# Decoder layer with self-attention, cross-attention and a routed gated feed-forward

A Trainium2 kernel in raw Bass, and a series of changes to it. Each change is traced through the code, then its result is given.

The kernel runs one decoder layer with a hand-written instruction queue per engine, ordered by named semaphores. Its first phase steps through STEPS = 4 * 32 = 128 pairs of head group and sequence: PE computes scores and mixes values from fp16 high and low parts, ScalarE takes exponentials, VectorE takes maxima and remainders, and Pool scales the probabilities. In the lines printed, the sync queue issues every DMA, the transposes of split and p_split among them. Output tiles of 128 rows are added to residuals in the three slots of xr and stored to x1, with xr0-xr2 and st0-st2 counting the loads and stores. The second phase reads x1 in six groups of five sequences and a last group of two for cross-attention and the feed-forward, with its weights split through stage_b.

## The inputs

The reference program's inputs, by name, type and shape:

~~~text
x: float32 [32, 100, 512]
ctx_512: float32 [32, 361, 128]
L0_attn_wq: float32 [512, 16, 128]
L0_attn_wk: float32 [512, 16, 128]
L0_attn_wv: float32 [512, 16, 128]
L0_attn_wo: float32 [16, 128, 512]
L0_attn_q_scale: float32 [128]
L0_attn_k_scale: float32 [128]
L0_xattn_Wq: float32 [512, 512]
L0_xattn_Wkv_expand: float32 [1024, 128]
L0_xattn_Wout: float32 [512, 512]
L0_ffn_Wg: float32 [1408, 512]
L0_ffn_Wu: float32 [1408, 512]
L0_ffn_Wd: float32 [512, 1408]
L0_ffn_Wr: float32 [8, 512]
L0_ffn_Ag: float32 [8, 16, 512]
L0_ffn_Bg: float32 [8, 1408, 16]
L0_ffn_Au: float32 [8, 16, 512]
L0_ffn_Bu: float32 [8, 1408, 16]
L0_ffn_Ad: float32 [8, 16, 1408]
L0_ffn_Bd: float32 [8, 512, 16]
~~~

## The kernel

This version passes the check below. Parts that the changes do not touch are left out, as marked.

~~~python
from contextlib import ExitStack
import numpy as np
import concourse.bass as bass
from concourse import mybir
ALU = mybir.AluOpType
ACT = mybir.ActivationFunctionType
AX = mybir.AxisListType
F32 = mybir.dt.float32
F16 = mybir.dt.float16
BF16 = mybir.dt.bfloat16
P = 128
S = 100
E = 512
KC = E // P
H = 16
D = 128
HG = 4
NHG = H // HG
GB = 5
TILES = 25
AHEAD = 4
SLOTS = 4
P_SCALE = 1024.0
ROWS = 112
ORING = 512
X_SCALE = 16.0
W_SCALE = 64.0
V_SCALE = 8.0
F = 1408
FC = F // P
NE = 8
R = 16
L = 128
CD = E // H
CV_SCALE = 32.0
H_SCALE = 8.0
LORA = 2.0
MEM = 53208
def tiles_of(nb):
    n = -(-nb * S // P)
    assert nb * S % n == 0
    return n, nb * S // n
def first_use(u):
    hg, t = divmod(u, TILES)
    return hg * 32 + max(0, -(-(t * P - (S - 1)) // S))
def projected_at(n):
    return [u for u in range(NHG * TILES) if first_use(u) - AHEAD == n]
def projected_step(u):
    return first_use(u) - AHEAD
def valued_at(n):
    return [u for u in range(NHG * TILES) if first_use(u) - 1 == n]
def summed_at(n):
    return [hg * TILES + t for hg in range(NHG) for t in range(TILES)
            if hg * 32 + (t * P + P - 1) // S + 2 == n]
def ring_runs(start, count, ring):
    at = start % ring
    first = min(count, ring - at)
    return [(0, at, first)] + ([(first, 0, count - first)] if first < count else [])
def decoder_layer(nc, x, wq, wk, wv, wo, q_scale, k_scale, ctxT_in, cwq, cwkv_in, cwo, wg, wu, wd,
                  ag, au, ad, bg, bu, bd, wr, x1, out):
    NB = x.shape[0] // S
    FULL, REST = NB // GB, NB % GB
    NT, TM = tiles_of(GB)
    GS = GB * S
    STEPS, ALL = NHG * NB, NHG * TILES
    assert NB * S == TILES * P and NB == 32
    with ExitStack() as ctx:
        def sb(name, shape, dt):
            return ctx.enter_context(nc.sbuf_tensor(name, shape, dt))
        def sem(name):
            return ctx.enter_context(nc.semaphore(name))
        mem = sb("mem", [P, MEM], F32)
        class Cut:
            def __init__(self, at):
                self.at = at
# ... lines 76 to 93 left out
        def weights_a():
            return (cut([KC, 3, HG * D], F16), cut([KC, 3, HG * D], F16), cut([HG, E], F16),
                    cut([HG, E], F16))
# ... lines 97 to 188 left out
        ss = cut([2, 2 * HG])
        ms = cut([2, 2 * HG])
        rr = cut([2, 2 * HG])
        mx = cut([HG])
        den = cut([HG])
        rden = cut([HG])
        ps = ctx.enter_context(nc.psum_tensor("ps", [P, 8, 512], F32))
        ps_v, ps_s, ps_w, ps_o = (ps[:, b, :] for b in range(4, 8))
        names = ("ident0 ident half scales qks wld0 wld1 whi wlo xin0 xin1 xin2 bst mv var rstd xn lnT xhi "
                 "xlo qp kp sqq sqk ss ms rr qf khi klo qhi qlo qkT0 qkT1 vp ve vb0 vb1 s mx exp den rden "
                 "norm phi plo pz pT0 pT1 vlo o ohi olo w xr0 xr1 xr2 add st0 st1 st2")
        s = {n: sem("s_" + n) for n in names.split()}
        names = ("wld0 wld1 whi wlo wkv mask rank y yn_in ctx out bst mv var rstd yn lnT lnhi lnlo "
                 "qp qpe ck cke v ve sc mx sub exp den rden norm pT pTe pv ohi olo w x2 "
                 "rl top rexp chain spread mT mTe a am ahi alo base gb sg0 ub lora gs us sgs "
                 "h hhi hlo ad dt dsum dhi dlo yp add moved")
        c = {n: sem("c_" + n) for n in names.split()}
        block = ctx.enter_context(nc.Block())
        FIRST_STEP = projected_step(0) - 4
        def turned_tile(n):
            return [u for u in projected_at(n + 1) if u < TILES]
        def normed_tile(n):
            return [u for u in projected_at(n + 2) if u < TILES]
        def loaded_tile(n):
            return [u for u in projected_at(n + 4) if u < TILES]
        UNITS = []
# ... lines 215 to 217 left out
        def bank(kind, u):
            return ps[:, UNITS.index((kind, u)) % 4, :]
        def bank_before(kind, u):
            i = UNITS.index((kind, u))
            return UNITS[i - 4] if i >= 4 else None
        def split_step(piece):
            hg, m = divmod(piece, 4)
            return (-5, -5, -2, 0)[m] if hg == 0 else (hg - 1) * NB + 6 * (m + 1)
        def load_step(piece):
            return ((FIRST_STEP, FIRST_STEP, -4, -2)[piece] if piece < 4
                    else max(split_step(piece - 2) + 1, split_step(piece) - 4))
        def pieces_split(n):
            return [k for k in range(4 * NHG) if split_step(k) == n]
        def pieces_loaded(n):
            return [k for k in range(4 * NHG) if load_step(k) == n]
        def turn_slots(u):
            return [u % SLOTS] + ([SLOTS] if u % SLOTS == 0 and u % TILES else [])
        def turned(u):
            return 16 * sum(len(turn_slots(k)) for k in range(u % 2, u + 1, 2))
# ... lines 237 to 243 left out
        def placed(u):
            return 16 * sum(len(value_runs(k)) for k in range(u % 2, u + 1, 2))
        def stored(w):
            return 16 * (w // 3 + 1)
        B_SPLIT = [98, 100, 102, 104, 106, 108, 110, 112, 114, 116, 118, 124, 126]
        B_ROWS, B_STATS, B_NORM = 111, 120, 122
        def slot_b(n):
            return 1 if n < len(B_SPLIT) else n % 2
        def fills_b(n):
            return sum(slot_b(k) == slot_b(n) for k in range(n + 1))
        def before_b(n):
            return max([k for k in range(n) if slot_b(k) == slot_b(n)], default=-1)
        def b_pieces_split(n):
            return [k for k, at in enumerate(B_SPLIT) if at == n]
        def b_pieces_loaded(n):
            return [k for k, at in enumerate(B_SPLIT) if at - 1 == n]
        def over_groups(eng, group):
            with eng.Fori(0, FULL - 1) as g:
                group(g, GB, GB)
            group(FULL - 1, GB, REST)
            if REST:
                group(FULL, REST, 0)
        LN_STATS_CHUNK, LN_ROWS_CHUNK = FC - 5, FC - 4
        OUT_PIECES = NT * (FC + 1)
        OUT_AT, OUT_AFTER = {}, (6, 6)
# ... lines 269 to 272 left out
        def out_tiles_at(b, nb, last_nb):
            done = [sum(map(sum, OUT_AT[nb][:n])) // (FC + 1) for n in (max(b - 1, 0), b)]
            return range(*done) if last_nb else range(0)
        QP_BANKS = (0, 1, 4, 5)
        def early_tiles(nb):
            nt, tm = tiles_of(nb)
            return [t for t in range(nt) if -(-(t + 1) * tm // S) <= nb - 1]
        w_src = [w.rearrange("(c p) n -> p c n", p=P) for w in (wq, wk, wv)]
        wo_src = wo.rearrange("(h d) n -> d h n", d=D)
        def piece_src(k):
            hg, m = divmod(k, 4)
            return (w_src[m][:, :, hg * 512:(hg + 1) * 512] if m < 3
                    else wo_src[:, hg * HG:(hg + 1) * HG, :])
# ... lines 286 to 291 left out
        B_PIECES = []
        def flat(ap):
            return ap if len(ap.shape) == 2 else ap.rearrange("p a b -> p (a b)")
        def add_piece(src, chunks, width, *parts):
            B_PIECES.append((src, chunks, width, parts))
        def add_pieces(hi, lo, src, chunks, width):
            step = max(1, 2048 // width)
            src = src.rearrange("(c p) n -> p c n", p=P)
# ... lines 300 to 319 left out
        B_FIRST = 6
        B_IN_A = len(B_SPLIT)
        def beside_first(b):
            return range(len(B_PIECES))[B_IN_A + 2 * b:B_IN_A + 2 * b + 2]
        LINKS = 18
        @block.sync
        def _(sp):
            def rows_of(dram, t0, nb):
                nt, tm = tiles_of(nb)
                return dram[bass.ds(t0, nt * tm), :].rearrange("(t p) e -> p t e", p=tm)
            def keys_of(b0, nb, skip=0):
                return ctxT_in[skip:, :, 0:S][bass.ds(b0, nb), :, :].rearrange("b l k -> l b k")
            def load_rows(buffer, src, nb, signal):
                nt, tm = tiles_of(nb)
                sp.dma_start(buffer[0:tm, 0:nt, :], src).then_inc(c[signal], 16)
            def load_keys(src, nb):
                sp.dma_start(ctxT[:, 0:nb * S].rearrange("l (b k) -> l b k", b=nb),
                             src).then_inc(c["ctx"], 16)
            def load_piece_b(n):
                src, chunks, width, _ = B_PIECES[n]
                if before_b(n) >= 0:
                    sp.wait_ge(c["wlo"], before_b(n) + 1)
                sp.dma_start(stage_b[:, slot_b(n), 0:chunks * width].rearrange(
                    "p (c n) -> p c n", c=chunks), src).then_inc(c[f"wld{slot_b(n)}"], 16)
            def load_piece(k):
                if k >= 2:
                    sp.wait_ge(s["wlo"], k - 1)
                sp.dma_start(stages[:, k % 2, :, :], piece_src(k)).then_inc(s[f"wld{k % 2}"], 16)
            def load_x(u):
                if u >= 3:
                    sp.wait_ge(s["lnT"], u - 2)
                sp.dma_start(xin[:, u % 3, :], x[u * P:(u + 1) * P, :]).then_inc(s[f"xin{u % 3}"], 16)
            def load_residual(w):
                t = w % TILES
                if w >= 3:
                    sp.wait_ge(s[f"st{w % 3}"], stored(w - 3))
                if w >= TILES:
                    sp.wait_ge(s[f"st{(w - TILES) % 3}"], stored(w - TILES))
                src = x if w < TILES else x1
                sp.dma_start(xr[:, w % 3, :], src[t * P:(t + 1) * P, :]).then_inc(s[f"xr{w % 3}"], 16)
            def store_sum(w):
                t = w % TILES
                sp.wait_ge(s["add"], w + 1)
                sp.dma_start(x1[t * P:(t + 1) * P, :], xr[:, w % 3, :]).then_inc(s[f"st{w % 3}"], 16)
            def turn_tile(u):
                if u >= SLOTS:
                    hg, t = divmod(u - SLOTS, TILES)
                    sp.wait_ge(s["s"], hg * NB + (t * P + P - 1) // S + 1)
                if u >= 2:
                    sp.wait_ge(s[f"qkT{u % 2}"], turned(u - 2))
                sp.wait_ge(s["klo"], u + 1)
                sp.wait_ge(s["qlo"], u + 1)
                for slot in turn_slots(u):
                    sp.dma_start_transpose(qkT[:, :, slot * P:(slot + 1) * P], split[:, u % 2, :]
                                           ).then_inc(s[f"qkT{u % 2}"], 16)
            def place_values(u):
                sp.wait_ge(s["vlo"], u + 1)
                if u >= 2:
                    sp.wait_ge(s[f"vb{u % 2}"], placed(u - 2))
                for n, row, to, count in value_runs(u):
                    if n >= 3:
                        sp.wait_ge(s["o"], n - 2)
                    sp.dma_start(v[to:to + count, n % 3, :, :], vt[row:row + count, u % 2, :, :]
                                 ).then_inc(s[f"vb{u % 2}"], 16)
            def turn_probs(n):
                sp.wait_ge(s["plo"], n + 1)
                if n >= 2:
                    sp.wait_ge(s["o"], n - 1)
                sp.dma_start_transpose(pT[:, n % 2, :, :],
                                       p_split[0:ROWS, n % 2, :, :, :].rearrange("p a h k -> p (a h k)")
                                       ).then_inc(s[f"pT{n % 2}"], 16)
            for n in range(FIRST_STEP, STEPS + 3):
                for u in valued_at(n - 1):
                    place_values(u)
                for w in summed_at(n - 1):
                    store_sum(w)
                    if w + 2 < ALL:
                        load_residual(w + 2)
                if n == -3:
                    load_residual(0)
                    load_residual(1)
                for u in loaded_tile(n):
                    load_x(u)
                for k in pieces_loaded(n):
                    load_piece(k)
                if n == FIRST_STEP + 1:
                    for m, scale in enumerate((q_scale, k_scale)):
                        sp.dma_start(qf[:, m, :], scale.rearrange("d o -> o d").to_broadcast([P, D])
                                     ).then_inc(s["scales"], 16)
                for k in b_pieces_loaded(n):
# ... lines 410 to 413 left out
                if n == B_ROWS:
                    sp.wait_ge(s["wlo"], 4 * NHG)
                    for w in range(3 * TILES, 3 * TILES + NT):
                        sp.wait_ge(s[f"st{w % 3}"], stored(w))
                    load_rows(yn, rows_of(x1, 0, GB), GB, "yn_in")
                    load_keys(keys_of(0, GB), GB)
# ... lines 420 to 423 left out
            def layer(g, nb, nxt):
# ... lines 425 to 427 left out
                if nxt:
                    ahead, keys = rows_of(x1[GS:, :], t0, nxt), keys_of(b0, nxt, GB)
                    sp.wait_ge(c["v"], g * GB + nb)
                    load_keys(keys, nxt)
                    sp.wait_ge(c["moved"], g + 1)
                    sp.wait_ge(c["yn"], g * 2 * NT + 2 * nt)
                    load_rows(yn, ahead, nxt, "yn_in")
                    sp.wait_ge(c["lnT"], (g + 1) * 2 * NT + tiles_of(nxt)[0])
                    load_rows(yn, ahead, nxt, "y")
                sp.wait_ge(c["add"], g * NT + nt)
                b0 = sp.snap(g * GB) if nxt == GB else g * GB
                sp.dma_start(rows_of(out, b0 * S, nb), y[0:tm, 0:nt, :]).then_inc(c["out"], 16)
            for n in range(B_IN_A, len(B_PIECES)):
                load_piece_b(n)
            sp.wait_ge(c["lnT"], NT)
            load_rows(yn, rows_of(x1, 0, GB), GB, "y")
            for w in range(ALL - 3, ALL):
                sp.wait_ge(s[f"st{w % 3}"], stored(w))
            over_groups(sp, layer)
            sp.wait_ge(c["out"], 16 * (FULL + (REST > 0)))
        @block.gpsimd
        def _(pool):
# ... lines 450 to 465 left out
            def ln_power(u):
                pool.wait_ge(s["var"], u + 1)
                pool.tensor_tensor(rstd[:, u % 2:u % 2 + 1], var[:, :], half[:, 0:1],
                                   ALU.pow).then_inc(s["rstd"], 1)
            def rms_power(u):
                pool.wait_ge(s["ms"], u + 1)
                pool.tensor_tensor(rr[:, u % 2, :], ms[:, u % 2, :], half[:, 0:2 * HG],
                                   ALU.pow).then_inc(s["rr"], 1)
            def norm(n):
                pool.wait_ge(s["rden"], n + 1)
                pool.tensor_tensor(probs[0:S, :, :], probs[0:S, :, :],
                                   rden[0:S, :].unsqueeze(2).to_broadcast([S, HG, S]),
                                   ALU.mult).then_inc(s["norm"], 1)
            def probs_lo(n):
                pool.wait_ge(s["phi"], n + 1)
                pool.tensor_tensor(p_split[0:S, n % 2, 1, :, 0:S], probs[0:S, :, :],
                                   p_split[0:S, n % 2, 0, :, 0:S], ALU.subtract).then_inc(s["plo"], 1)
            def power(a, b, tm, count):
                pool.wait_ge(c["var"], count)
                pool.tensor_tensor(stats[3][0:tm, a:b], stats[2][0:tm, a:b], half[0:tm, a:b],
                                   ALU.pow).then_inc(c["rstd"], 1)
            pool.memset(p_split[:, :, :, :, :], 0.0).then_inc(s["pz"], 1)
            for n in range(FIRST_STEP, STEPS):
                for u in projected_at(n - 1):
                    rms_power(u)
                for u in normed_tile(n):
                    ln_power(u)
                if 0 <= n + 1 < STEPS:
                    norm(n + 1)
                    probs_lo(n + 1)
                if n == B_STATS:
                    power(0, NT, TM, 1)
            pool.wait_ge(s["wlo"], 4 * NHG)
            for e in range(NE):
                pool.memset(rank[:, :, e:e + 1], float(NE - e)).then_inc(c["rank"], 1)
            def layer(g, nb, nxt):
                gs = nb * S
                for j in range(FC):
                    for i in range(3):
                        if i == 0:
# ... lines 506 to 520 left out
            def cross_attention(g, nb, last_nb):
                nt, tm = tiles_of(nb)
                for b in range(nb):
                    for i in range(4):
                        pool.wait_ge(c["rden"], g * 4 * GB + 4 * b + i + 1)
                        pool.tensor_tensor(cprobs[0:S, i, :, :], cprobs[0:S, i, :, :],
                                           crden[0:S, i, :].unsqueeze(2).to_broadcast([S, HG, S]),
                                           ALU.mult).then_inc(c["norm"], 1)
                for t in range(nt):
                    power(t, t + 1, tm, g * (NT + 1) + t + 2)
                if last_nb:
                    pool.wait_ge(c["out"], g * 16)
                pool.wait_ge(c["x2"], g * NT + nt)
                pool.tensor_tensor(y[0:tm, 0:nt, :], yn[0:tm, 0:nt, :],
                                   one[0:tm, :].unsqueeze(2).to_broadcast([tm, nt, E]),
                                   ALU.mult).then_inc(c["moved"], 1)
            cross_attention(0, GB, 0)
            over_groups(pool, layer)
        @block.scalar
        def _(act):
            def split_hi(k):
                act.wait_ge(s[f"wld{k % 2}"], 16 * (k // 2 + 1))
                if k >= 8:
                    act.wait_ge(s["w"], TILES * (k // 4 - 1))
                act.activation(piece(k, True), stages[:, k % 2, :, :], ACT.Copy,
                               scale=W_SCALE).then_inc(s["whi"], 1)
            def split_b_hi(n):
# ... lines 548 to 553 left out
                elif n < 11:
                    act.wait_ge(s["vp"], 3 * TILES + F // P)
                    act.wait_ge(s["kp"], 3 * TILES + F // P)
                elif n < 15:
                    act.wait_ge(s["vp"], 3 * TILES + 2 * F // P)
                    act.wait_ge(s["kp"], 3 * TILES + 2 * F // P)
                elif n == 15:
                    act.wait_ge(s["vp"], ALL)
                    act.wait_ge(s["kp"], ALL)
                else:
                    act.wait_ge(s["w"], ALL)
                for hi, _, a, b in parts:
                    src = stage_b[:, slot_b(n), a:b]
# ... lines 567 to 570 left out
            def rows_hi(u):
                act.wait_ge(s["lnT"], u + 1)
                act.activation(xT_hi[:, :, u * P:(u + 1) * P],
                               bank("rows", u).rearrange("p (c t) -> p c t", c=KC),
                               ACT.Copy).then_inc(s["xhi"], 1)
            def squares(u):
                for m, kind in enumerate(("q", "k")):
                    act.wait_ge(s[kind + "p"], u + 1)
                    if u or m:
                        act.wait_ge(s["ss"], 2 * u + m)
                    act.activation(sq[:, :, :], bank(kind, u).rearrange("p (h d) -> p h d", d=D),
                                   ACT.Square).then_inc(s["sq" + kind], 1)
            def split_qk(u):
                part = split[:, u % 2, :].rearrange("p (m a h d) -> p m a h d", m=2, a=2, h=HG)
                act.wait_ge(s["rr"], u + 1)
                if u >= 2:
                    act.wait_ge(s[f"qkT{u % 2}"], turned(u - 2))
                for h in range(HG):
                    act.activation(part[:, 1, 0, h, :], bank("k", u)[:, h * D:(h + 1) * D], ACT.Copy,
                                   scale=rr[:, u % 2, HG + h:HG + h + 1]).then_inc(s["khi"], 1)
                act.wait_ge(s["qf"], u + 1)
                act.activation(part[:, 0, 0, :, :], qf[:, :, :], ACT.Copy).then_inc(s["qhi"], 1)
            def exponentials(n):
                act.wait_ge(s["mx"], n + 1)
                if n:
                    act.wait_ge(s["plo"], n)
                for h in range(HG):
                    op = act.activation(probs[0:S, h, :], ps_s[0:S, h * S:(h + 1) * S], ACT.Exp,
                                        bias=mx[0:S, h:h + 1], accum_out=den[0:S, h:h + 1])
                op.then_inc(s["exp"], 1)
            def probs_hi(n):
                act.wait_ge(s["norm"], n + 1)
                if n == 0:
                    act.wait_ge(s["pz"], 1)
                if n >= 2:
                    act.wait_ge(s[f"pT{n % 2}"], 16 * (n // 2))
                act.activation(p_split[0:S, n % 2, 0, :, 0:S], probs[0:S, :, :],
                               ACT.Copy).then_inc(s["phi"], 1)
            def take_v(u):
                act.wait_ge(s["vp"], u + 1)
                if u >= 2:
                    act.wait_ge(s[f"vb{u % 2}"], placed(u - 2))
                act.activation(vt[:, u % 2, 0, :], ps_v[:, :], ACT.Copy,
                               scale=V_SCALE / (X_SCALE * W_SCALE)).then_inc(s["ve"], 1)
            def take_o_hi(n):
                act.wait_ge(s["o"], n + 1)
                old = n * S + S - 1 - ORING
                if old >= 0:
                    act.wait_ge(s["w"], old // P + 1)
                for col, at, count in ring_runs(n * S, S, ORING):
                    op = act.activation(oT_hi[:, :, at:at + count],
                                        ps_o[:, 0:HG * S].rearrange("p (h t) -> p h t", h=HG)
                                        [:, :, col:col + count], ACT.Copy, scale=1 / P_SCALE)
                op.then_inc(s["ohi"], 1)
            for n in range(FIRST_STEP, STEPS + 2):
                if 0 <= n - 2 < STEPS:
                    take_o_hi(n - 2)
                if 0 <= n + 1 < STEPS:
                    exponentials(n + 1)
                for u in valued_at(n):
                    take_v(u)
                for u in turned_tile(n):
                    rows_hi(u)
                for u in projected_at(n - 1):
                    split_qk(u)
                if 0 <= n + 1 < STEPS:
# ... lines 637 to 643 left out
            def row_hi(count, t, tm, bank):
                act.wait_ge(c["lnT"], count + t + 1)
                act.activation(yT_hi[:, :, t * tm:(t + 1) * tm],
                               ps[:, bank, 0:KC * tm].rearrange("p (c t) -> p c t", c=KC),
                               ACT.Copy).then_inc(c["lnhi"], 1)
            def cross_attention(g, nb, last_nb):
                nt, tm = tiles_of(nb)
                gs = nb * S
                for t in range(nt):
                    row_hi(g * 2 * NT, t, tm, t % 2)
                for b in range(nb):
                    act.wait_ge(c["v"], g * GB + b + 1)
                    act.activation(cv[0:S, b, :], ps[0:S, 2 + b % 2, :], ACT.Copy,
                                   scale=CV_SCALE).then_inc(c["ve"], 1)
                if last_nb:
                    act.wait_ge(c["dsum"], g)
                    act.activation(d_hi[:, 0:last_nb * S], tmp[:, 0, 0:last_nb * S],
                                   ACT.Copy).then_inc(c["dhi"], 1)
                for m in range(KC):
                    act.wait_ge(c["qp"], g * KC + m + 1)
                    act.activation(qpT[:, m, 0:gs], ps[:, QP_BANKS[m], 0:gs], ACT.Copy,
                                   scale=float(CD) ** -0.5 / (X_SCALE * W_SCALE)
                                   ).then_inc(c["qpe"], 1)
                for b in range(nb + 1):
                    for i in range(4):
                        if b:
                            r = 4 * (b - 1) + i
                            act.wait_ge(c["pT"], g * 4 * GB + r + 1)
                            if b >= 2:
                                act.wait_ge(c["pv"], g * 4 * GB + 4 * (b - 1))
                            act.activation(cpT[0:S, i, :, :],
                                           ps[0:S, 4 + i % 2, 0:HG * S].rearrange(
                                               "p (h t) -> p h t", h=HG),
                                           ACT.Copy).then_inc(c["pTe"], 1)
                        if b < nb:
                            act.wait_ge(c["sub"], g * 4 * GB + 4 * b + i + 1)
                            act.activation(cprobs[0:S, i, :, :], cprobs[0:S, i, :, :],
                                           ACT.Exp).then_inc(c["exp"], 1)
                    for n in (beside_first(b) if not last_nb else []):
                        split_b_hi(n)
                    if b:
                        act.wait_ge(c["pv"], g * 4 * GB + 4 * b)
                        act.activation(coT_hi[:, :, (b - 1) * S:b * S],
                                       ps[:, 6, 0:KC * S].rearrange("p (c t) -> p c t", c=KC),
                                       ACT.Copy).then_inc(c["ohi"], 1)
                for t in range(nt):
                    row_hi(g * 2 * NT + nt, t, tm, t)
# ... lines 691 to 741 left out
        def _(dve):
            def split_lo(k):
                dve.wait_ge(s["whi"], k + 1)
                dve.scalar_tensor_tensor(out=piece(k, False), in0=stages[:, k % 2, :, :],
                                         scalar=W_SCALE, in1=piece(k, True),
                                         op0=ALU.mult, op1=ALU.subtract).then_inc(s["wlo"], 1)
# ... lines 748 to 772 left out
            def rows_lo(u):
                dve.wait_ge(s["xhi"], u + 1)
                dve.tensor_tensor(xT_lo[:, :, u * P:(u + 1) * P],
                                  bank("rows", u).rearrange("p (c t) -> p c t", c=KC),
                                  xT_hi[:, :, u * P:(u + 1) * P],
                                  ALU.subtract).then_inc(s["xlo"], 1)
            def sum_squares(u, m):
                i = u % 2
                dve.wait_ge(s["sq" + "qk"[m]], u + 1)
                dve.tensor_reduce(ss[:, i, m * HG:(m + 1) * HG], sq[:, :, :], AX.X,
                                  ALU.add).then_inc(s["ss"], 1)
            def mean_square(u):
                i = u % 2
                dve.wait_ge(s["ss"], 2 * u + 2)
                dve.tensor_scalar(ms[:, i, :], ss[:, i, :], 1.0 / D,
                                  1e-6 * (X_SCALE * W_SCALE) ** 2, ALU.mult,
                                  ALU.add).then_inc(s["ms"], 1)
            def scale_q(u):
                dve.wait_ge(s["rr"], u + 1)
                for h in range(HG):
                    op = dve.scalar_tensor_tensor(out=qf[:, h, :], in0=bank("q", u)[:, h * D:(h + 1) * D],
                                                  scalar=rr[:, u % 2, h:h + 1], in1=qks[:, :],
                                                  op0=ALU.mult, op1=ALU.mult)
                op.then_inc(s["qf"], 1)
            def split_qk(u):
                part = split[:, u % 2, :].rearrange("p (m a h d) -> p m a h d", m=2, a=2, h=HG)
                dve.wait_ge(s["khi"], HG * (u + 1))
                for h in range(HG):
                    op = dve.scalar_tensor_tensor(out=part[:, 1, 1, h, :],
                                                  in0=bank("k", u)[:, h * D:(h + 1) * D],
                                                  scalar=rr[:, u % 2, HG + h:HG + h + 1],
                                                  in1=part[:, 1, 0, h, :],
                                                  op0=ALU.mult, op1=ALU.subtract)
                op.then_inc(s["klo"], 1)
                dve.wait_ge(s["qhi"], u + 1)
                dve.tensor_tensor(part[:, 0, 1, :, :], qf[:, :, :], part[:, 0, 0, :, :],
                                  ALU.subtract).then_inc(s["qlo"], 1)
            def largest_scores(n):
                dve.wait_ge(s["s"], n + 1)
                dve.tensor_reduce(mx[0:S, :], ps_s[0:S, 0:HG * S].rearrange("p (h t) -> p h t", h=HG),
                                  AX.X, ALU.max, negate=True).then_inc(s["mx"], 1)
            def inverse_sum(n):
                dve.wait_ge(s["exp"], n + 1)
                dve.tensor_scalar(den[0:S, :], den[0:S, :], 1 / P_SCALE, None,
                                  ALU.mult).then_inc(s["den"], 1)
                if n:
                    dve.wait_ge(s["norm"], n)
                dve.wait_ge(s["den"], n + 1)
                dve.reciprocal(rden[0:S, :], den[0:S, :]).then_inc(s["rden"], 1)
            def take_o_lo(n):
                dve.wait_ge(s["ohi"], n + 1)
                for col, at, count in ring_runs(n * S, S, ORING):
                    op = dve.scalar_tensor_tensor(
                        out=oT_lo[:, :, at:at + count],
                        in0=ps_o[:, 0:HG * S].rearrange("p (h t) -> p h t", h=HG)[:, :, col:col + count],
                        scalar=1 / P_SCALE, in1=oT_hi[:, :, at:at + count], op0=ALU.mult,
                        op1=ALU.subtract)
                op.then_inc(s["olo"], 1)
            def take_v_lo(u):
                dve.wait_ge(s["ve"], u + 1)
                dve.scalar_tensor_tensor(out=vt[:, u % 2, 1, :], in0=ps_v[:, :],
                                         scalar=V_SCALE / (X_SCALE * W_SCALE), in1=vt[:, u % 2, 0, :],
                                         op0=ALU.mult, op1=ALU.subtract).then_inc(s["vlo"], 1)
            def add_wo(w):
                dve.wait_ge(s["w"], w + 1)
                dve.wait_ge(s[f"xr{w % 3}"], 16 * (w // 3 + 1))
                dve.scalar_tensor_tensor(out=xr[:, w % 3, :], in0=ps_w[:, :],
                                         scalar=1.0 / (V_SCALE * W_SCALE), in1=xr[:, w % 3, :],
                                         op0=ALU.mult, op1=ALU.add).then_inc(s["add"], 1)
            def row_stats(count, a, b, tm):
                bst, mv, var, _ = stats
# ... lines 844 to 850 left out
                dve.tensor_scalar(var[0:tm, a:b], mv[0:tm, a:b, 1], 1e-5, 1 / X_SCALE ** 2,
                                  ALU.add, ALU.mult).then_inc(c["var"], 1)
            def norm_row(out_rows, t, tm, rstd_count):
                _, mv, _, rstd = stats
                dve.wait_ge(c["rstd"], rstd_count)
                dve.tensor_scalar(out_rows[0:tm, t, :], yn[0:tm, t, :], mv[0:tm, t, 0:1],
                                  rstd[0:tm, t:t + 1], ALU.subtract, ALU.mult).then_inc(c["yn"], 1)
            def row_lo(count, t, tm, bank):
                dve.wait_ge(c["lnhi"], count + t + 1)
                dve.tensor_tensor(yT_lo[:, :, t * tm:(t + 1) * tm],
                                  ps[:, bank, 0:KC * tm].rearrange("p (c t) -> p c t", c=KC),
                                  yT_hi[:, :, t * tm:(t + 1) * tm], ALU.subtract).then_inc(c["lnlo"], 1)
            def first_stats(g, nb):
                nt, tm = tiles_of(nb)
                dve.wait_ge(c["yn_in"], g * 16 + 16)
                row_stats(g * 2 * NT, 0, nt, tm)
            def first_rows(g, nb):
                nt, tm = tiles_of(nb)
                for t in range(nt):
                    norm_row(yn, t, tm, g * (NT + 1) + 1)
            for n in range(FIRST_STEP, STEPS + 3):
                for w in summed_at(n - 1):
                    add_wo(w)
                if 0 <= n + 1 < STEPS:
                    largest_scores(n + 1)
                if 0 <= n - 2 < STEPS:
                    take_o_lo(n - 2)
                for u in projected_at(n - 1):
                    sum_squares(u, 1)
                    mean_square(u)
                for u in normed_tile(n):
                    ln_stats(u)
                if n == -4:
                    dve.wait_ge(s["scales"], 32)
                    dve.tensor_tensor(qks[:, :], qf[:, 0, :], qf[:, 1, :],
                                      ALU.mult).then_inc(s["qks"], 1)
# ... lines 887 to 909 left out
            def add_out(g, t, tm):
# ... lines 911 to 913 left out
                dve.scalar_tensor_tensor(out=y[0:tm, t, :], in0=ps[0:tm, 7, :],
                                         scalar=1 / (H_SCALE * W_SCALE), in1=y[0:tm, t, :],
                                         op0=ALU.mult, op1=ALU.add).then_inc(c["add"], 1)
            def sum_down(g, gs):
                dve.wait_ge(c["ad"], g * FC + FC)
# ... lines 919 to 923 left out
                dve.tensor_tensor(tmp[:, 0, 0:gs], tmp[:, 0, 0:gs], tmp[:, 1, 0:gs],
                                  ALU.add).then_inc(c["dsum"], 1)
                dve.wait_ge(c["dhi"], g + 1)
                dve.tensor_tensor(d_lo[:, 0:gs], tmp[:, 0, 0:gs], d_hi[:, 0:gs],
                                  ALU.subtract).then_inc(c["dlo"], 1)
            def cross_attention(g, nb, last_nb):
                nt, tm = tiles_of(nb)
# ... lines 931 to 971 left out
                def norm(t):
                    norm_row(nrm, t, tm, g * (NT + 1) + t + 2)
# ... lines 974 to 1013 left out
                def link(ins):
                    ins.then_inc(c["chain"], 1)
                    chain[0] = chain[0] + 1
                    dve.wait_ge(c["chain"], chain[0])
                def wide(name):
                    return col[name][0:tm, 0:nt].unsqueeze(2).to_broadcast([tm, nt, NE])
# ... lines 1020 to 1094 left out
        def _(pe):
            pe.wait_ge(s["ident"], 1)
            def three(out_ap, pairs):
                mm = None
                for i, (ah, al, bh, bl) in enumerate(pairs):
                    pe.matmul(out_ap, ah, bh, start=(i == 0), stop=False)
                    pe.matmul(out_ap, ah, bl, start=False, stop=False)
                    mm = pe.matmul(out_ap, al, bh, start=False, stop=(i == len(pairs) - 1))
                return mm
            def bank_free(kind, u):
                before = bank_before(kind, u)
                if before:
                    pe.wait_ge(s[{"rows": "xlo", "q": "qf", "k": "klo"}[before[0]]], before[1] + 1)
            def turn_rows(u):
                pe.wait_ge(s["xn"], u + 1)
# ... lines 1110 to 1114 left out
            def project_qk(u):
# ... lines 1116 to 1118 left out
                if hg == 0:
                    pe.wait_ge(s["xlo"], t + 1)
                for m, (kind, signal) in enumerate((("q", "qp"), ("k", "kp"))):
                    pe.wait_ge(s["wlo"], 4 * hg + m + 1)
                    bank_free(kind, u)
                    three(bank(kind, u), [(xT_hi[:, e, a:b], xT_lo[:, e, a:b], qkv_hi[:, e, m, :],
                                        qkv_lo[:, e, m, :]) for e in range(KC)]).then_inc(s[signal], 1)
            def scores(n):
                hg, b = divmod(n, NB)
                u, first = hg * TILES + (b * S + S - 1) // P, hg * TILES + b * S // P
                at = first % SLOTS * P + b * S % P
                for k in (u - 1, u):
                    if k >= 0:
                        pe.wait_ge(s[f"qkT{k % 2}"], turned(k))
                if n:
                    pe.wait_ge(s["exp"], n)
                for h in range(HG):
                    q_hi, q_lo, k_hi, k_lo = (qkT[:, i * HG + h, at:at + S] for i in range(4))
                    mm = three(ps_s[0:S, h * S:(h + 1) * S], [(q_hi, q_lo, k_hi, k_lo)])
                mm.then_inc(s["s"], 1)
            def project_v(u):
                hg, t = divmod(u, TILES)
                qkv_hi, qkv_lo, _, _ = w_a[hg % 2]
                a, b = t * P, (t + 1) * P
                pe.wait_ge(s["wlo"], 4 * hg + 3)
                if hg == 0:
                    pe.wait_ge(s["xlo"], t + 1)
                if u:
                    pe.wait_ge(s["vlo"], u)
                three(ps_v[:, :], [(xT_hi[:, e, a:b], xT_lo[:, e, a:b], qkv_hi[:, e, 2, :],
                                    qkv_lo[:, e, 2, :]) for e in range(KC)]).then_inc(s["vp"], 1)
            def mix_values(n):
                pe.wait_ge(s[f"pT{n % 2}"], 16 * (n // 2 + 1))
                hg, b = divmod(n, NB)
                last = hg * TILES + (b * S + S - 1) // P
                for u in (last - 1, last):
                    if u >= 0:
                        pe.wait_ge(s[f"vb{u % 2}"], placed(u))
                if n:
                    pe.wait_ge(s["olo"], n)
                for h in range(HG):
                    a, b = h * D, (h + 1) * D
                    mm = three(ps_o[:, h * S:(h + 1) * S],
                               [(v[0:S, n % 3, 0, a:b], v[0:S, n % 3, 1, a:b],
                                 pT[0:S, n % 2, h, 0:S], pT[0:S, n % 2, HG + h, 0:S])])
                mm.then_inc(s["o"], 1)
            def project_wo(w):
# ... lines 1166 to 1168 left out
                pe.wait_ge(s["olo"], hg * NB + (t * P + P - 1) // S + 1)
                if w:
                    pe.wait_ge(s["add"], w)
                at = w * P % ORING
                three(ps_w[:, :], [(oT_hi[:, h, at:at + P], oT_lo[:, h, at:at + P], out_hi[:, h, :],
                                    out_lo[:, h, :]) for h in range(HG)]).then_inc(s["w"], 1)
            for n in range(FIRST_STEP, STEPS + 2):
                if 0 <= n + 1 < STEPS:
                    scores(n + 1)
                for u in valued_at(n):
                    project_v(u)
                for u in turned_tile(n):
                    turn_rows(u)
                for u in projected_at(n):
                    project_qk(u)
                if 0 <= n - 1 < STEPS:
                    mix_values(n - 1)
                for w in summed_at(n):
                    project_wo(w)
            pe.wait_ge(s["add"], ALL)
            pe.wait_ge(c["wlo"], B_FIRST)
            pe.wait_ge(c["wkv"], 16)
            pe.wait_ge(c["mask"], 5)
            def turn_row(count, src, t, tm, bank):
                pe.wait_ge(c["yn"], count + t + 1)
                for e in range(KC):
# ... lines 1195 to 1197 left out
            def chunks(w):
                return [w[:, e, :] for e in range(KC)]
            def wide(out_ap, w_hi, w_lo, a, b, gs):
                return three(out_ap, [(w_hi[e][:, a:b], w_lo[e][:, a:b],
                                       yT_hi[:, e, 0:gs], yT_lo[:, e, 0:gs]) for e in range(KC)])
            def project_out(g, piece, tm):
# ... lines 1204 to 1207 left out
                elif j == 0:
                    pe.wait_ge(c["add"], g * NT + t)
                h_hi, h_lo, w_hi, w_lo = ((hb_hi[:, j, a:b], hb_lo[:, j, a:b], wd_hi[:, j, :],
                                           wd_lo[:, j, :]) if j < FC else
# ... lines 1212 to 1231 left out
                def some_out(n):
                    for _ in range(n if last_nb else 0):
                        project_out(g - 1, made[0], tiles_of(last_nb)[1])
                        made[0] += 1
# ... lines 1236 to 1381 left out
def kernel(x, ctx_512, L0_attn_wq, L0_attn_wk, L0_attn_wv, L0_attn_wo, L0_attn_q_scale,
# ... lines 1383 to 1386 left out
    def rows(w):
        return np.asarray(w).reshape(-1, np.asarray(w).shape[-1])
    B = x.shape[0]
# ... lines 1390 to 1414 left out
    args = [nc.dram_tensor(f"in_{n}", a.shape, F32, kind="ExternalInput").ap()
            for n, a in laid.items()]
    args.append(nc.dram_tensor("x1", (B * S, E), F32, kind="Internal").ap())
    args.append(nc.dram_tensor("out", (B * S, E), F32, kind="ExternalOutput").ap())
# ... lines 1419 to 1422 left out
~~~

## The check

Each version is built for the chip and then run in the instruction-level simulator with its race detector on. The run must end, and the outputs must be finite and agree with the reference within bounds. A version can fail by a data race (a PSUM bank conflict among them), a semaphore race, a deadlock, NaN or inf, wrong values, a read of memory that it has not written, or a refusal by the build. The simulator fills memory that was never written with NaN and refuses most reads of bytes that still belong to an earlier tile.

## Change 1, to the kernel above

~~~diff
--- before.py
+++ after.py
@@ -437,6 +437,7 @@
                 sp.wait_ge(c["add"], g * NT + nt)
                 b0 = sp.snap(g * GB) if nxt == GB else g * GB
                 sp.dma_start(rows_of(out, b0 * S, nb), y[0:tm, 0:nt, :]).then_inc(c["out"], 16)
+            sp.wait_ge(s["o"], STEPS)
             for n in range(B_IN_A, len(B_PIECES)):
                 load_piece_b(n)
             sp.wait_ge(c["lnT"], NT)
@@ -484,8 +485,20 @@
                 pool.wait_ge(c["var"], count)
                 pool.tensor_tensor(stats[3][0:tm, a:b], stats[2][0:tm, a:b], half[0:tm, a:b],
                                    ALU.pow).then_inc(c["rstd"], 1)
+            def load_residual(w):
+                t = w % TILES
+                if w >= 3:
+                    pool.wait_ge(s[f"st{w % 3}"], stored(w - 3))
+                if w >= TILES:
+                    pool.wait_ge(s[f"st{(w - TILES) % 3}"], stored(w - TILES))
+                src = x if w < TILES else x1
+                pool.dma_start(xr[:, w % 3, :], src[t * P:(t + 1) * P, :]).then_inc(s[f"xr{w % 3}"], 16)
+            def store_sum(w):
+                t = w % TILES
+                pool.wait_ge(s["add"], w + 1)
+                pool.dma_start(x1[t * P:(t + 1) * P, :], xr[:, w % 3, :]).then_inc(s[f"st{w % 3}"], 16)
             pool.memset(p_split[:, :, :, :, :], 0.0).then_inc(s["pz"], 1)
-            for n in range(FIRST_STEP, STEPS):
+            for n in range(FIRST_STEP, STEPS + 3):
                 for u in projected_at(n - 1):
                     rms_power(u)
                 for u in normed_tile(n):
@@ -493,6 +506,13 @@
                 if 0 <= n + 1 < STEPS:
                     norm(n + 1)
                     probs_lo(n + 1)
+                for w in summed_at(n - 1):
+                    store_sum(w)
+                    if w + 2 < ALL:
+                        load_residual(w + 2)
+                if n == -3:
+                    load_residual(0)
+                    load_residual(1)
                 if n == B_STATS:
                     power(0, NT, TM, 1)
             pool.wait_ge(s["wlo"], 4 * NHG)
~~~

The change adds load_residual and store_sum to the Pool queue, calls them in a Pool loop extended to STEPS + 3, keeps the sync queue's own calls, and makes the sync queue wait for s["o"] before load_piece_b. Two things are to be checked: whether s["o"] reaches STEPS without later sync-queue work, and whether each count of xr0-xr2 and st0-st2 stands for one known transfer of its xr slot.

mix_values(n - 1) runs for n from 1 to 128, and its last matmul carries `mm.then_inc(s["o"], 1)`: 128 increments for STEPS = 128. In the sync loop's last trip store_sum(99) waits s["add"] for 100. That needs project_wo(99), which waits s["olo"] for 96 + 31 + 1 = 128, and so all of s["o"]. The new wait needs nothing behind it.

Both the sync loop and the Pool loop hold `if n == -3:` with load_residual(0). For w = 0 the tests `if w >= 3:` and `if w >= TILES:` are false, so neither call waits. Each writes xr[:, 0, :] and adds 16 to s["xr0"], while add_wo(0) waits for 16 and cannot tell which transfer landed.

The Trainium skill, page "DMA: Bandwidth & Descriptors", leaves only a waited completion semaphore to order two transfers, and Pool's load_residual(0) waits for none. The two writes of slot 0 are unordered, and a late one can replace add_wo's sum. The doubled store_sum calls are a second fault, but summed_at yields its first tile at 3, well after n = -3.

Verdict: it fails with a data race.

Result: the version failed with a data race.

~~~text
RaceCondition: Single-core race (core 0)
WRITE(mem) without proper synchronization with prior op WRITE(mem) that updates s_xr0 to 16, but this WRITE only waited on s_xr0 >= 0. Both are SDMA packets (numbered per (queue, engine) ring, over the whole run, in the order their producers registered them): prior is packets on HWDGE queue of SP (qSPDynamicHW) engines 0,1,2,3,4,5,6,7,8,9,10,11,12,13,14,15 (#9 on engine 0); current is packets on SWDGE queue 0 (qPoolDynamic) engines 0,1,2,3,4,5,6,7,8,9,10,11,12,13,14,15 (#0 on engine 0): different DMA queues, and nothing but a waited semaphore orders packets across queues. Remedy: wait the earl [cut]
[cut]
~~~

## Change 2, to the kernel above

~~~diff
--- before.py
+++ after.py
@@ -195,7 +195,7 @@
         ps = ctx.enter_context(nc.psum_tensor("ps", [P, 8, 512], F32))
         ps_v, ps_s, ps_w, ps_o = (ps[:, b, :] for b in range(4, 8))
         names = ("ident0 ident half scales qks wld0 wld1 whi wlo xin0 xin1 xin2 bst mv var rstd xn lnT xhi "
-                 "xlo qp kp sqq sqk ss ms rr qf khi klo qhi qlo qkT0 qkT1 vp ve vb0 vb1 s mx exp den rden "
+                 "xlo qp kp sqq sqk ss ms rr qf khi klo qhi qlo qkT0 qkT1 vp ve vb0 vb1 s mx sub exp den rden "
                  "norm phi plo pz pT0 pT1 vlo o ohi olo w xr0 xr1 xr2 add st0 st1 st2")
         s = {n: sem("s_" + n) for n in names.split()}
         names = ("wld0 wld1 whi wlo wkv mask rank y yn_in ctx out bst mv var rstd yn lnT lnhi lnlo "
@@ -591,13 +591,9 @@
                 act.wait_ge(s["qf"], u + 1)
                 act.activation(part[:, 0, 0, :, :], qf[:, :, :], ACT.Copy).then_inc(s["qhi"], 1)
             def exponentials(n):
-                act.wait_ge(s["mx"], n + 1)
-                if n:
-                    act.wait_ge(s["plo"], n)
-                for h in range(HG):
-                    op = act.activation(probs[0:S, h, :], ps_s[0:S, h * S:(h + 1) * S], ACT.Exp,
-                                        bias=mx[0:S, h:h + 1], accum_out=den[0:S, h:h + 1])
-                op.then_inc(s["exp"], 1)
+                act.wait_ge(s["sub"], n + 1)
+                act.activation(probs[0:S, :, :], probs[0:S, :, :],
+                               ACT.Exp).then_inc(s["exp"], 1)
             def probs_hi(n):
                 act.wait_ge(s["norm"], n + 1)
                 if n == 0:
@@ -622,9 +618,9 @@
                                         ps_o[:, 0:HG * S].rearrange("p (h t) -> p h t", h=HG)
                                         [:, :, col:col + count], ACT.Copy, scale=1 / P_SCALE)
                 op.then_inc(s["ohi"], 1)
-            for n in range(FIRST_STEP, STEPS + 2):
-                if 0 <= n - 2 < STEPS:
-                    take_o_hi(n - 2)
+            for n in range(FIRST_STEP, STEPS + 1):
+                if 0 <= n - 1 < STEPS:
+                    take_o_hi(n - 1)
                 if 0 <= n + 1 < STEPS:
                     exponentials(n + 1)
                 for u in valued_at(n):
@@ -807,17 +803,26 @@
                 dve.wait_ge(s["qhi"], u + 1)
                 dve.tensor_tensor(part[:, 0, 1, :, :], qf[:, :, :], part[:, 0, 0, :, :],
                                   ALU.subtract).then_inc(s["qlo"], 1)
-            def largest_scores(n):
+            def subtract_max(n):
+                sc = ps_s[0:S, 0:HG * S].rearrange("p (h t) -> p h t", h=HG)
                 dve.wait_ge(s["s"], n + 1)
-                dve.tensor_reduce(mx[0:S, :], ps_s[0:S, 0:HG * S].rearrange("p (h t) -> p h t", h=HG),
-                                  AX.X, ALU.max, negate=True).then_inc(s["mx"], 1)
+                dve.tensor_reduce(mx[0:S, :], sc, AX.X, ALU.max).then_inc(s["mx"], 1)
+                if n:
+                    dve.wait_ge(s["plo"], n)
+                dve.wait_ge(s["mx"], n + 1)
+                dve.tensor_tensor(probs[0:S, :, :], sc,
+                                  mx[0:S, :].unsqueeze(2).to_broadcast([S, HG, S]),
+                                  ALU.subtract).then_inc(s["sub"], 1)
             def inverse_sum(n):
                 dve.wait_ge(s["exp"], n + 1)
+                dve.tensor_reduce(den[0:S, :], probs[0:S, :, :], AX.X,
+                                  ALU.add).then_inc(s["den"], 1)
+                if n:
+                    dve.wait_ge(s["norm"], n)
+                dve.wait_ge(s["den"], 2 * n + 1)
                 dve.tensor_scalar(den[0:S, :], den[0:S, :], 1 / P_SCALE, None,
                                   ALU.mult).then_inc(s["den"], 1)
-                if n:
-                    dve.wait_ge(s["norm"], n)
-                dve.wait_ge(s["den"], n + 1)
+                dve.wait_ge(s["den"], 2 * n + 2)
                 dve.reciprocal(rden[0:S, :], den[0:S, :]).then_inc(s["rden"], 1)
             def take_o_lo(n):
                 dve.wait_ge(s["ohi"], n + 1)
@@ -872,9 +877,9 @@
                 for w in summed_at(n - 1):
                     add_wo(w)
                 if 0 <= n + 1 < STEPS:
-                    largest_scores(n + 1)
-                if 0 <= n - 2 < STEPS:
-                    take_o_lo(n - 2)
+                    subtract_max(n + 1)
+                if 0 <= n - 1 < STEPS:
+                    take_o_lo(n - 1)
                 for u in projected_at(n - 1):
                     sum_squares(u, 1)
                     mean_square(u)
@@ -1131,7 +1136,7 @@
                     if k >= 0:
                         pe.wait_ge(s[f"qkT{k % 2}"], turned(k))
                 if n:
-                    pe.wait_ge(s["exp"], n)
+                    pe.wait_ge(s["sub"], n)
                 for h in range(HG):
                     q_hi, q_lo, k_hi, k_lo = (qkT[:, i * HG + h, at:at + S] for i in range(4))
                     mm = three(ps_s[0:S, h * S:(h + 1) * S], [(q_hi, q_lo, k_hi, k_lo)])
@@ -1175,6 +1180,8 @@
             for n in range(FIRST_STEP, STEPS + 2):
                 if 0 <= n + 1 < STEPS:
                     scores(n + 1)
+                if 0 <= n - 1 < STEPS:
+                    mix_values(n - 1)
                 for u in valued_at(n):
                     project_v(u)
                 for u in turned_tile(n):
~~~

The change moves the maximum's subtraction and the sum into subtract_max and inverse_sum, leaves one Exp to ScalarE, takes attention outputs one step earlier, and adds a mix_values call before project_v. Two things are to be checked: whether scores may overwrite ps_s once s["sub"] reaches n, and whether mix_values runs once per step, so that each count of s["o"] stands for one finished ps_o.

scores(n) now waits `pe.wait_ge(s["sub"], n)`. subtract_max(n - 1) reads ps_s twice on VectorE: in the reduction, and in the tensor_tensor whose completion raises s["sub"] to n. The wait on s["mx"] between them ends the first read. exponentials now reads probs and no longer ps_s. At that count ps_s has been read out, so this place holds.

The PE loop calls mix_values(n - 1) after scores(n + 1), and the older call after project_qk(u) is still there. At n = 1 both are mix_values(0). The guard `if n:` before `pe.wait_ge(s["olo"], n)` skips the wait for step 0, and the pT0 and vb0 counts were already met for the first call.

The first call raises s["o"] to 1, which releases take_o_hi(0) to read ps_o on ScalarE. The second call writes ps_o again with nothing in it waiting for that read. The Trainium skill, page "PSUM — Partial Sum Buffer", counts a PE write beside a ScalarE read of one bank as a collision. s["o"] at 2 would also release take_o_hi(1) early, but that comes later in ScalarE's queue.

Verdict: it fails with a data race.

Result: the version failed with a data race.

~~~text
PsumBankConflict: PSUM bank conflict (core 0): PE WRITE(ps) and the earlier Activation READ(ps) both use PSUM bank 7, partitions 0-31, and nothing orders them: the earlier instruction is Activation instruction #44 and engine PE is only synchronized with Activation instructions through #41. Two engines may not access one 2048-byte PSUM bank within the same 32-partition quadrant at the same time, reads included and whether or not their bytes overlap (here partitions 0-127 on Activation and 0-127 on PE): the bank is one single-ported RAM per partition and the hardware does not arbitrate. On trn2 the NEFF runs to completion and NRT reports TRAINIUM_NC_ERROR_TYPE_PSUM_COLLISION (NRT_EXEC_COMPLETED_WITH_ERR, code 1004), a colliding read can return corrupted data and a colliding Activation or DVE write is mostly dropped; measured for every pairing of a PE write, an Activation read or write and a DVE read or write in one block, clean across quadrants and across banks. Order the two with a semaphore wait, or put them on different banks. (neuron-cc's scheduler fences such pairs, in a pass concourse does not run; Tile serializes the accesses to each PSUM bank.)
[cut]
~~~

## Change 3, to the kernel above

~~~diff
--- before.py
+++ after.py
@@ -534,6 +534,8 @@
                 pool.tensor_tensor(y[0:tm, 0:nt, :], yn[0:tm, 0:nt, :],
                                    one[0:tm, :].unsqueeze(2).to_broadcast([tm, nt, E]),
                                    ALU.mult).then_inc(c["moved"], 1)
+            for w in range(ALL - 3, ALL):
+                pool.wait_ge(s[f"st{w % 3}"], stored(w))
             cross_attention(0, GB, 0)
             over_groups(pool, layer)
         @block.scalar
~~~

The change makes the Pool queue wait on st0, st1 and st2 for the last three x1 stores before it starts cross_attention(0, GB, 0). Two things are to be checked: whether stored(w) for those three tiles equals a count that store_sum on the sync queue reaches, and whether those stores, and the s["add"] counts they wait for, depend on no Pool instruction placed after the wait.

stored(w) is 16 * (w // 3 + 1). ALL is 100, so the loop covers w = 97, 98 and 99: st1 for 528, st2 for 528 and st0 for 544. store_sum adds 16 per tile on the sync queue. Tiles 0, 3, ..., 99 give st0 34 * 16 = 544, and the 33 tiles of st1 and of st2 give 528 each. The last one falls at summed_at(129), inside the sync loop's final trip n = 130, so every count is reached.

store_sum(99) waits s["add"] for 100, from add_wo(99), which waits s["w"] for 100 and its xr load. project_wo(99) waits s["olo"] for 96 + 31 + 1 = 128, and that leads through s["ohi"] and s["o"] to the transpose of step 127, which waits s["plo"] for 128. Pool issues norm(127) and probs_lo(127) at n = 126 of its own loop, with rms_power and ln_power there too, and `power(0, NT, TM, 1)` at n = 120. The rank memsets also precede the wait. PE stands at `pe.wait_ge(s["add"], ALL)` before its second phase, so those counts draw on no Pool work of cross_attention.

Verdict: it passes the check.

Result: the version passed the check.
